# A change to a kernel

A Trainium2 kernel in raw Bass. Each change is traced through the code before it is run; then its result is given, and at the end why.

## The inputs

From the reference program:

~~~python
kernel_name = 'mk_decoder_postln_d1_seqx_r4_b4a2d5'
~~~

The reference program's inputs, by name, type and shape:

~~~text
x: float32 [32, 112, 256]
ctx_1024: float32 [32, 375, 256]
mask_Bx1xSxS2_bk1: bool [32, 1, 112, 375]
L0_attn_W: float32 [256, 256]
L0_xattn_Wq: float32 [256, 256]
L0_xattn_bq: float32 [256]
L0_xattn_Wk: float32 [256, 256]
L0_xattn_bk: float32 [256]
L0_xattn_Wv: float32 [256, 256]
L0_xattn_bv: float32 [256]
L0_xattn_Wo: float32 [256, 256]
L0_xattn_bo: float32 [256]
L0_ffn_Wr: float32 [256, 8]
L0_ffn_Wi: float32 [8, 256, 256]
L0_ffn_Wo: float32 [8, 256, 256]
~~~

## The kernel

This version passes the check below. Parts that the changes do not touch are left out, as marked.

~~~python
from contextlib import ExitStack
import concourse.bass as bass
from concourse import mybir
fp32, f32r, u8, u32 = mybir.dt.float32, mybir.dt.float32r, mybir.dt.uint8, mybir.dt.uint32
ALU = mybir.AluOpType
ACT = mybir.ActivationFunctionType
AX = mybir.AxisListType
BATCH, TOK, DIM, KEYS = 32, 112, 256, 375
HEADS, HEAD_DIM, EXPERTS = 16, 16, 8
KT = 3
KP = KEYS // KT
KEYS_EVEN = KEYS + KEYS % 2
DC = DIM // 128
PAIRS = 4
CHUNK_HEADS = 128 // HEAD_DIM
HEAD_ORDER = [CHUNK_HEADS * c + h for c in range(DC) for h in (0, 2, 4, 6, 1, 3, 5, 7)]
QUADS = HEADS // 4
SLOTS = HEADS + 4
BIG = 1e15
THRESH = 0.01
NEPS = 1e-5
SELF_SCALE = DIM ** -0.5
Q_SCALE = HEAD_DIM ** -0.5
RING = 4
TRING = 8
S_BANKS, T_BANKS, O_BANK, G_BANKS = (0, 1), (2, 3), 4, (5, 6, 7)
USES = [("x1T", 0, "G2"), ("m0", 1, "G1"), ("rb", 1, "O"), ("qT", 2, "G2"), ("K0", 3, "G0"), ("Wo", 4, "G1"), ("Sc", 5, "G2"),
# ... lines 28 to 30 left out
WEIGHT_USES = [("E0", 3, "G1"), ("E1", 9, "G0"), ("E2", 10, "G1"), ("E3", 14, "G0")]
STAGES = {"self": (2, ("Sc", "PT", "att")),
# ... lines 33 to 37 left out
EXPERTS_PER = 4
STAGE_OF = {use: stage for stage, (_, uses) in STAGES.items() for use in uses}
ALL_USES = sorted(USES + WEIGHT_USES, key=lambda use: use[1])
FIRST, LAST = -2, BATCH + 2
class Chain:
    def __init__(self, sem, names):
        self.sem, self.names, self.at = sem, list(names), 0
    def did(self, name):
        assert self.names[self.at] == name, (self.names[self.at], name)
        self.at = (self.at + 1) % len(self.names)
        return self.sem
    def to(self, name, at):
        return count(at, len(self.names), self.names.index(name) + 1)
def count(at, per, k):
    t, c = at
    return per * c + k if isinstance(t, int) else 2 * per * t + (per * c + k)
def turn(at, per):
    t, c = at
    turns = 16 * per * (c // 2 + 1)
    return turns if isinstance(t, int) else 16 * per * t + turns
def due(value):
    return not isinstance(value, int) or value > 0
def shift(at, by):
    return at[0], at[1] + by
def row(at):
    t, c = at
    return c if isinstance(t, int) else 2 * t + c
def active(stage, it):
    if stage == "weights":
        return 0 <= it + 1 < EXPERTS // EXPERTS_PER
    return 0 <= it + STAGES[stage][0] < BATCH
def previous_use(n, it):
    back, m, bank = 0, n - 1, ALL_USES[n][2]
    while it + back >= FIRST:
        while m >= 0:
            name = ALL_USES[m][0]
            if ALL_USES[m][2] == bank and active(STAGE_OF[name], it + back):
                return name, back + STAGES[STAGE_OF[name]][0]
            m -= 1
        back -= 1
        m = len(ALL_USES) - 1
    return None
def decoder_layer(nc, x, x_T, context_T, mask, attn_w_T, wq, bq, wk, bk, wv, bv, wo, bo, wr, wi_T, wout,
                  consts, out):
    ctx = ExitStack()
    with ctx:
        def sb(name, shape, dt=fp32):
            return ctx.enter_context(nc.sbuf_tensor(name, shape, dt))
        def sem(name):
            return ctx.enter_context(nc.semaphore(name))
        const_sb = sb("const_sb", [128, 128 + 2 + EXPERTS])
        ident = const_sb[:, 0:128]
        head_masks = const_sb[:, 128:130]
        expert_ids = const_sb[0:TOK, 130:130 + EXPERTS]
        ones = sb("ones", [128, TOK])
        wq_sb = sb("wq_sb", [128, DC, DIM])
        wk_hi, wk_lo = sb("wk_hi", [128, DC, DIM], f32r), sb("wk_lo", [128, DC, DIM], f32r)
        wv_hi, wv_lo = sb("wv_hi", [128, DC, DIM], f32r), sb("wv_lo", [128, DC, DIM], f32r)
        wo_sb = sb("wo_sb", [128, DC, DIM])
        w_sum = sb("w_sum", [TOK, DIM])
        bq_col = sb("bq_col", [128, DC])
# ... lines 99 to 111 left out
        mask_add = [sb(f"mask_add{k}", [TOK, KEYS]) for k in range(2)]
# ... lines 113 to 131 left out
        x1T = sb("x1T", [128, DC, TOK])
        ctx_hi = [sb(f"ctx_hi{k}", [128, DC, KEYS_EVEN], f32r) for k in range(2)]
        ctx_lo = [sb(f"ctx_lo{k}", [128, DC, KEYS_EVEN], f32r) for k in range(2)]
        k_hi = sb("k_hi", [128, DC, KEYS], f32r)
        k_lo = sb("k_lo", [128, DC, KEYS], f32r)
        attn_wT = k_lo[:, :, 0:DIM].bitcast(fp32)
        q_sb = sb("q_sb", [128, DC, TOK])
        q_hi = sb("q_hi", [128, DC, 2, TOK], f32r)
        q_lo = sb("q_lo", [128, DC, 2, TOK], f32r)
        stats = [sb(f"stats{n}", [TOK, 6]) for n in range(3)]
        moments = [sb(f"moments{n}", [TOK, 2]) for n in range(3)]
        minus_half = sb("minus_half", [TOK, 1])
        var_eps = [sb(f"var_eps{n}", [TOK, 1]) for n in range(3)]
        rstd = [sb(f"rstd{n}", [TOK, 1]) for n in range(3)]
        k_stack = [sb(f"k_stack{k}", [96, DC, PAIRS, KEYS_EVEN], f32r) for k in range(2)]
        q_stack = [sb(f"q_stack{k}", [96, DC, PAIRS, 2, TOK], f32r) for k in range(2)]
        v_sb = [sb(f"v_sb{k}", [KP, KT, HEADS // 2, 3, HEAD_DIM]) for k in range(2)]
        masked = sb("masked", [TOK, RING, KEYS])
        nmax = sb("nmax", [TOK, HEADS])
        probs = sb("probs", [TOK, RING, KEYS])
        probs_sum = [sb(f"probs_sum{k}", [TOK, HEADS]) for k in range(2)]
        probsT = sb("probsT", [KP, TRING, KT * TOK])
# ... lines 154 to 176 left out
        psum = ctx.enter_context(nc.psum_tensor("psum", [128, 8, 512], fp32))
        shared = dict(zip(("G0", "G1", "G2", "O"), G_BANKS + (O_BANK,)))
        bank_of = {name: psum[:, shared[bank], :] for name, _, bank in ALL_USES}
        o_bank = psum[:, O_BANK, :]
        consts_in, attn_w_in, weights_in = sem("consts_in"), sem("attn_w_in"), sem("weights_in")
        WEIGHTS = 9
# ... lines 183 to 186 left out
        k_stacked = [[sem(f"k_stacked{k}_{pair}") for pair in range(PAIRS)] for k in range(2)]
        q_stacked = [[sem(f"q_stacked{k}_{pair}") for pair in range(PAIRS)] for k in range(2)]
        out_written = [sem(f"out_written{k}") for k in range(2)]
        setup_dve, setup_pe = sem("setup_dve"), sem("setup_pe")
        setup_pool, waits_passed = sem("setup_pool"), sem("waits_passed")
        scores_ready, masked_ready = sem("scores_ready"), sem("masked_ready")
        probs_ready, probsT_ready = sem("probs_ready"), sem("probsT_ready")
        probsT_copied, pv_done = sem("probsT_copied"), sem("pv_done")
        pe_steps = {stage: Chain(sem(f"pe_{stage}"), [u for u, _, _ in ALL_USES if STAGE_OF[u] == stage])
                    for stage in ("self", "proj", "join", "moe", "weights")}
        act_steps = {stage: Chain(sem(f"act_{stage}"), names) for stage, names in (
            ("self", ["ctx_hi", "self_exp", "sparseT"]),
            ("proj", ["x1T", "q0", "q1", "k_hi0", "k_hi1"]),
            ("join", ["o_sb", "x2_hi", "gate_exp"]),
            ("weights", [f"we_hi{j}" for j in range(EXPERTS_PER)]))}
        dve_steps = {stage: Chain(sem(f"dve_{stage}"), names) for stage, names in (
            ("self", ["self_max", "self_nmax", "self_rsum", "self_p", "sparse", "vacuum", "sparse_den",
                      "vac_scaled", "sparse_r", "x_cas", "y1", "stats1", "moments1", "x1"]),
            ("proj", ["q_hi0", "q_hi1", "q_lo0", "q_lo1", "k_lo0", "k_lo1", "v0", "v1", "v2"]),
            ("attn", ["rden", "rden_wide"]),
            ("join", ["attnT", "y2", "stats2", "moments2", "x2", "x2_lo", "cross_logits", "gate_max",
                      "gate_r", "gate_p", "top_p", "top_i", "top_f", "gate_a", "gate_b", "gate"]),
            ("moe", [f"e{e}" for e in range(EXPERTS)] + ["stats3", "moments3", "out"]),
            ("weights", [f"we_lo{j}" for j in range(EXPERTS_PER)]))}
        pool_steps = {stage: Chain(sem(f"pool_{stage}"), names) for stage, names in (
            ("self", ["ctx_lo", "var1", "rstd1"]), ("proj", ["mask", "x1_bo"]), ("join", ["var2", "rstd2"]),
            ("moe", ["var3", "rstd3"]))}
        pe_self, pe_proj, pe_join, pe_moe, pe_weights = pe_steps.values()
        act_self, act_proj, act_join, act_weights = act_steps.values()
        dve_self, dve_proj, dve_attn, dve_join, dve_moe, dve_weights = dve_steps.values()
        pool_self, pool_proj, pool_join, pool_moe = pool_steps.values()
        taken = {"Sc": (act_steps, "self_exp"), "PT": (act_steps, "sparseT"),
                 "att": (dve_steps, "y1"), "x1T": (act_steps, "x1T"),
                 "qT": (act_steps, "q1"), "K0": (dve_steps, "k_lo0"),
                 "K1": (dve_steps, "k_lo1"), "V0": (dve_steps, "v0"), "V1": (dve_steps, "v1"), "V2": (dve_steps, "v2"),
                 "rb": (dve_steps, "attnT"), "Wo": (dve_steps, "y2"), "x2T": (dve_steps, "x2_lo"),
                 "lg": (dve_steps, "gate_max"), "m0": (dve_steps, "e1"), "m1": (dve_steps, "e3"),
                 "m2": (dve_steps, "e5"), "m3": (dve_steps, "e7")}
        for j in range(EXPERTS_PER):
            taken[f"E{j}"] = (dve_steps, f"we_lo{j}")
        def settle(eng):
            eng.sem_inc(waits_passed, 1)
        def run(eng, iteration):
            for it in range(FIRST, LAST + 1):
                iteration((0, it), it)
        def stages(it):
            return [active(stage, it) for stage in ("self", "proj", "attn", "join", "moe")]
        def batches(at):
            return *[shift(at, ahead) for ahead in (2, 1, 0, -1, -2)], at[1] % 2
        block = ctx.enter_context(nc.Block())
        @block.sync
        def _(sp):
            def load_x(at):
                k = at[1] % 2
                sp.dma_start(xT[k][:, :, :], x_T[row(at)]).then_inc(x_in[k], 16)
                sp.dma_start(x_sb[k][:, :], x[row(at)]).then_inc(x_in[k], 16)
            def load_context(at):
                k = at[1] % 2
                sp.dma_start(ctx_sb[k][:, :, :], context_T[row(at)]).then_inc(ctx_in[k], 16)
            def load_mask(at):
                k = at[1] % 2
                sp.dma_start(mask_u8[k][:, :], mask[row(at)]).then_inc(mask_in[k], 16)
# ... lines 249 to 263 left out
            def expert_weights(part):
                e = slice(part * EXPERTS_PER, (part + 1) * EXPERTS_PER)
                for dst, src in ((wiT, wi_T), (wout_sb, wout)):
                    sp.dma_start(dst[:, :, :, :], src[e].rearrange("e (c p) n -> p e c n", p=128))\
                      .then_inc(wi_in[part], 16)
            def iteration(at, it):
                own, proj, attn, join, moe = stages(it)
                s, p, a, o, m, k = batches(at)
                if active("self", it + 1):
                    if due(dve_self.to("x1", p)):
                        sp.wait_ge(dve_self.sem, dve_self.to("x1", p))
                    settle(sp)
                    load_x(shift(at, 3))
                    if due(act_self.to("ctx_hi", p)):
                        sp.wait_ge(act_self.sem, act_self.to("ctx_hi", p))
                    if due(pool_self.to("ctx_lo", p)):
                        sp.wait_ge(pool_self.sem, pool_self.to("ctx_lo", p))
                    load_context(shift(at, 3))
                if active("proj", it + 1) and it > FIRST:
                    if due(pool_proj.to("mask", a)):
                        sp.wait_ge(pool_proj.sem, pool_proj.to("mask", a))
                    settle(sp)
                    load_mask(shift(at, 2))
                if active("moe", it - 1):
                    sp.wait_ge(dve_moe.sem, dve_moe.to("out", shift(m, -1)))
                    settle(sp)
                    sp.dma_start(out[row(shift(m, -1))], out_sb[1 - k][:, :]).then_inc(out_written[1 - k], 16)
                if proj:
                    if due(count(o, HEADS, HEADS)):
                        sp.wait_ge(scores_ready, count(o, HEADS, HEADS))
                    settle(sp)
                    sp.wait_ge(dve_proj.sem, dve_proj.to("q_lo1", p))
                    settle(sp)
                    for n in range(PAIRS):
                        for g, part in enumerate((q_hi, q_hi, q_lo)):
                            sp.dma_start(q_stack[1 - k][32 * g:32 * g + 32, :, n, :, :].bitcast(fp32),
                                         part[32 * n:32 * n + 32, :, :, :].bitcast(fp32))\
                                           .then_inc(q_stacked[1 - k][n], 16)
                    sp.wait_ge(act_proj.sem, act_proj.to("k_hi1", p))
                    settle(sp)
                    sp.wait_ge(dve_proj.sem, dve_proj.to("k_lo1", p))
                    settle(sp)
                    for n in range(PAIRS):
                        for g, part in enumerate((k_hi, k_lo, k_hi)):
                            sp.dma_start(k_stack[1 - k][32 * g:32 * g + 32, :, n, 0:KEYS].bitcast(fp32),
                                         part[32 * n:32 * n + 32, :, :].bitcast(fp32))\
                                           .then_inc(k_stacked[1 - k][n], 16)
                if it == FIRST:
                    expert_weights(0)
                if it == FIRST + 1:
                    sp.wait_ge(pe_weights.sem, pe_weights.to("E3", p))
                    expert_weights(1)
            run(sp, iteration)
            for k in range(2):
                sp.wait_ge(out_written[k], 16 * BATCH // 2)
        @block.gpsimd
        def _(pool):
            nc.gpsimd.memset(minus_half[:, :], -0.5).then_inc(setup_pool, 1)
            pool.wait_ge(setup_pool, 1)
            pool.wait_ge(weights_in, 16 * WEIGHTS)
            def inverse_deviation(n, stage, batch):
                pool.wait_ge(dve_steps[stage].sem, dve_steps[stage].to(f"moments{n}", batch))
                settle(pool)
                nc.gpsimd.tensor_scalar(
                    var_eps[n - 1][:, :], moments[n - 1][:, 1:2], NEPS, None, ALU.add)\
                      .then_inc(pool_steps[stage].did(f"var{n}"), 1)
                pool.wait_ge(pool_steps[stage].sem, pool_steps[stage].to(f"var{n}", batch))
                nc.gpsimd.tensor_tensor(
                    rstd[n - 1][:, :], var_eps[n - 1][:, :], minus_half[:, :], ALU.pow)\
                      .then_inc(pool_steps[stage].did(f"rstd{n}"), 1)
            def iteration(at, it):
                own, proj, attn, join, moe = stages(it)
                s, p, a, o, m, k = batches(at)
                if proj:
                    pool.wait_ge(mask_in[1 - k], turn(p, 1))
                    if due(count(o, HEADS, HEADS)):
                        pool.wait_ge(masked_ready, count(o, HEADS, HEADS))
                    if active("moe", it - 1):
                        pool.wait_ge(dve_moe.sem, dve_moe.to("out", shift(m, -1)))
                    settle(pool)
                    nc.gpsimd.tensor_scalar(
                        mask_add[1 - k][:, :], mask_u8[1 - k][:, :],
                        BIG, None, ALU.mult).then_inc(pool_proj.did("mask"), 1)
                if join:
                    inverse_deviation(2, "join", o)
                if proj:
                    pool.wait_ge(dve_self.sem, dve_self.to("x1", p))
                    if join:
                        pool.wait_ge(dve_join.sem, dve_join.to("x2", o))
                    nc.gpsimd.tensor_tensor(
                        x1_bo[1 - k][:, :], x1[1 - k][:, :], bo_row[:, :], ALU.add)\
                          .then_inc(pool_proj.did("x1_bo"), 1)
                if own:
                    pool.wait_ge(dve_self.sem, dve_self.to("vac_scaled", s))
                    pool.wait_ge(act_self.sem, act_self.to("ctx_hi", s))
                    nc.gpsimd.tensor_tensor(
                        ctx_lo[k][:, :, :], ctx_sb[k][:, :, :], ctx_hi[k][:, :, :].bitcast(fp32), ALU.subtract)\
                          .then_inc(pool_self.did("ctx_lo"), 1)
                if own:
                    inverse_deviation(1, "self", s)
                if moe:
                    inverse_deviation(3, "moe", m)
            run(pool, iteration)
        @block.scalar
        def _(act):
            def iteration(at, it):
                own, proj, attn, join, moe = stages(it)
                s, p, a, o, m, k = batches(at)
                def exponent(a, n):
                    h = HEAD_ORDER[n]
                    act.wait_ge(masked_ready, count(a, HEADS, n + 1))
                    if due(count(a, HEADS, n - RING + 1)):
                        act.wait_ge(probsT_ready, count(a, HEADS, n - RING + 1))
                    nc.scalar.activation(probs[:, n % RING, :], masked[:, n % RING, :], ACT.Exp,
                                         bias=nmax[:, n:n + 1], scale=-1.0,
                                         accum_out=probs_sum[a[1] % 2][:, h:h + 1]).then_inc(probs_ready, 1)
                for n in range(SLOTS):
# ... lines 381 to 383 left out
                        act.wait_ge(pe_proj.sem, pe_proj.to("x1T", p))
# ... lines 385 to 399 left out
                    if attn and 3 <= n < HEADS + 3:
                        i = n - 3
                        act.wait_ge(probsT_ready, count(a, HEADS, i + 1))
                        if due(count(a, QUADS, i // 4 - 1)):
                            act.wait_ge(pv_done, count(a, QUADS, i // 4 - 1))
                        nc.scalar.activation(probsT[:, i % TRING, :], psum[0:KP, T_BANKS[i % 2], 0:KT * TOK],
                                             ACT.Copy).then_inc(probsT_copied, 1)
                    if attn and 0 < n < HEADS:
                        exponent(a, n)
                    if n == SLOTS - 1 and active("attn", it + 1):
                        exponent(p, 0)
                    if proj and n == 3:
                        act.wait_ge(pe_proj.sem, pe_proj.to("qT", p))
                        for c in range(DC):
                            nc.scalar.activation(
                                q_sb[:, c, :], bank_of["qT"][:, c * TOK:(c + 1) * TOK], ACT.Identity,
                                bias=bq_col[:, c:c + 1]).then_inc(act_proj.did(f"q{c}"), 1)
                    if own and n == 6:
                        act.wait_ge(dve_self.sem, dve_self.to("self_nmax", s))
                        nc.scalar.activation(
                            self_exp[:, :], bank_of["Sc"][0:TOK, 0:TOK], ACT.Exp, bias=self_nmax[:, :],
                            scale=SELF_SCALE, accum_out=self_sum[:, :]).then_inc(act_self.did("self_exp"), 1)
                    if proj and n in (4, 7):
                        c = (n - 4) // 3
                        act.wait_ge(pe_proj.sem, pe_proj.to(f"K{c}", p))
                        if c == 0 and attn:
                            act.wait_ge(scores_ready, count(a, HEADS, PAIRS))
                        nc.scalar.activation(
                            k_hi[:, c, :], bank_of[f"K{c}"][:, 0:KEYS], ACT.Identity, bias=bk_col[:, c:c + 1])\
                              .then_inc(act_proj.did(f"k_hi{c}"), 1)
                    if own and n == 12:
                        act.wait_ge(pe_self.sem, pe_self.to("PT", s))
                        nc.scalar.activation(
                            sparseT[:, :], bank_of["PT"][0:TOK, 0:TOK], ACT.Copy)\
# ... lines 434 to 444 left out
                    for name, slot, _ in WEIGHT_USES:
                        if active("weights", it) and name[0] == "E" and slot + 1 == n:
                            e = EXPERTS_PER * p[1] + int(name[1])
                            act.wait_ge(pe_weights.sem, pe_weights.to(name, p))
                            nc.scalar.activation(
                                we_hi[:, :, e * DIM:(e + 1) * DIM],
                                bank_of[name].rearrange("p (c n) -> p c n", c=DC),
                                ACT.Copy).then_inc(act_weights.did(f"we_hi{name[1]}"), 1)
            run(act, iteration)
        @block.vector
        def _(dve):
            for k in range(2):
                nc.vector.memset(v_sb[k][:, :, :, 1, :], 0.0)
                nc.vector.memset(k_stack[k][:, :, :, KEYS:KEYS_EVEN].bitcast(fp32), 0.0)
            nc.vector.memset(ones[:, :], 1.0).then_inc(setup_dve, 1)
            def split_weights(weights, done):
                for src, hi, lo in weights:
                    nc.vector.tensor_copy(hi[:, :, :], src[:, :, :]).then_inc(setup_dve, 1)
                for n, (src, hi, lo) in enumerate(weights):
                    dve.wait_ge(setup_dve, done + n + 1)
                    nc.vector.tensor_tensor(lo[:, :, :], src[:, :, :], hi[:, :, :].bitcast(fp32), ALU.subtract)\
                      .then_inc(setup_dve, 1)
            def low_product(j, w):
                dve.wait_ge(act_weights.sem, act_weights.to(f"we_hi{j}", w))
                e = EXPERTS_PER * w[1] + j
                nc.vector.tensor_tensor(
                    we_lo[:, :, e * DIM:(e + 1) * DIM], bank_of[f"E{j}"].rearrange("p (c n) -> p c n", c=DC),
                    we_hi[:, :, e * DIM:(e + 1) * DIM].bitcast(fp32), ALU.subtract)\
                  .then_inc(dve_weights.did(f"we_lo{j}"), 1)
            def iteration(at, it):
                own, proj, attn, join, moe = stages(it)
                s, p, a, o, m, k = batches(at)
                def head(a, n):
                    dve.wait_ge(scores_ready, count(a, HEADS, n + 1))
                    if due(count(a, HEADS, n - RING + 1)):
                        dve.wait_ge(probs_ready, count(a, HEADS, n - RING + 1))
                    if n == 0:
                        dve.wait_ge(pool_proj.sem, pool_proj.to("mask", a))
                    settle(dve)
                    k = a[1] % 2
                    nc.vector.tensor_tensor_reduce(
                        masked[:, n % RING, :], psum[0:TOK, S_BANKS[n % 2], 0:KEYS],
                        mask_add[k][:, :], 1.0, 3.0e38, ALU.add, ALU.min,
                        nmax[:, n:n + 1]).then_inc(masked_ready, 1)
                def expert(e):
                    dve.wait_ge(pe_moe.sem, pe_moe.to(f"m{e // 2}", m))
                    if e:
                        dve.wait_ge(dve_moe.sem, dve_moe.to(f"e{e - 1}", m))
                    else:
                        dve.wait_ge(dve_join.sem, dve_join.to("gate", m))
                        if due(dve_moe.to("out", shift(m, -1))):
                            dve.wait_ge(dve_moe.sem, dve_moe.to("out", shift(m, -1)))
                    nc.vector.scalar_tensor_tensor(
                        out=mix[:, :], in0=bank_of[f"m{e // 2}"][0:TOK, (e % 2) * DIM:(e % 2 + 1) * DIM],
                        scalar=gate[k][:, e:e + 1], in1=mix[:, :] if e else x2[k][:, :],
                        op0=ALU.mult, op1=ALU.add).then_inc(dve_moe.did(f"e{e}"), 1)
                def low_keys(c):
                    dve.wait_ge(act_proj.sem, act_proj.to(f"k_hi{c}", p))
                    nc.vector.scalar_tensor_tensor(
                        out=k_lo[:, c, :], in0=bank_of[f"K{c}"][:, 0:KEYS], scalar=bk_col[:, c:c + 1],
                        in1=k_hi[:, c, :].bitcast(fp32), op0=ALU.add, op1=ALU.subtract)\
                          .then_inc(dve_proj.did(f"k_lo{c}"), 1)
                def values(j):
                    dve.wait_ge(pe_proj.sem, pe_proj.to(f"V{j}", p))
                    nc.vector.tensor_tensor(
                        v_sb[1 - k][:, j, :, 0:3:2, :],
                        bank_of[f"V{j}"][0:KP, 0:DIM].rearrange("p (h e d) -> p h e d", e=2, d=HEAD_DIM),
                        bv_row[0:KP, :].rearrange("p (h e d) -> p h e d", e=2, d=HEAD_DIM), ALU.add)\
                          .then_inc(dve_proj.did(f"v{j}"), 1)
                for n in range(SLOTS):
                    if it == FIRST and n == 13:
                        dve.wait_ge(setup_pe, 1)
                        nc.vector.tensor_copy(w_sum[:, :], psum[0:TOK, 2, 0:DIM]).then_inc(setup_dve, 1)
                    if attn and 1 < n < HEADS:
                        head(a, n)
                    if n == 1 and active("moe", it - 1):
                        dve.wait_ge(pool_moe.sem, pool_moe.to("rstd3", shift(m, -1)))
                        if due(turn(shift(m, -2), 1)):
                            dve.wait_ge(out_written[k], turn(shift(m, -2), 1))
                        nc.vector.tensor_scalar(
                            out_sb[1 - k][:, :], mix[:, :], moments[2][:, 0:1], rstd[2][:, :],
                            ALU.subtract, ALU.mult).then_inc(dve_moe.did("out"), 1)
                    if n == 2 and join:
                        dve.wait_ge(pe_join.sem, pe_join.to("rb", o))
                        dve.wait_ge(act_join.sem, act_join.to("o_sb", o))
                        nc.vector.tensor_tensor(
                            attnT[:, :], o_sb[:, :], bank_of["rb"][:, 0:DC * TOK], ALU.mult)\
                              .then_inc(dve_join.did("attnT"), 1)
                    if n == 3 and moe:
                        expert(0)
                        expert(1)
                    if n == 4 and proj:
                        dve.wait_ge(act_proj.sem, act_proj.to("q1", p))
                        if attn:
                            dve.wait_ge(scores_ready, count(a, HEADS, PAIRS))
                        for half in range(2):
                            nc.vector.tensor_scalar(
                                q_hi[:, :, half, :], q_sb[:, :, :], head_masks[:, half:half + 1], None, ALU.mult)\
                                  .then_inc(dve_proj.did(f"q_hi{half}"), 1)
                    if n == 5 and proj:
                        for half in range(2):
                            dve.wait_ge(dve_proj.sem, dve_proj.to("q_hi1", p))
                            nc.vector.scalar_tensor_tensor(
                                out=q_lo[:, :, half, :], in0=q_sb[:, :, :],
                                scalar=head_masks[:, half:half + 1],
                                in1=q_hi[:, :, half, :].bitcast(fp32), op0=ALU.mult, op1=ALU.subtract)\
                                  .then_inc(dve_proj.did(f"q_lo{half}"), 1)
                    if n == 5:
                        if join:
                            dve.wait_ge(pe_join.sem, pe_join.to("Wo", o))
                            dve.wait_ge(pool_proj.sem, pool_proj.to("x1_bo", o))
                            nc.vector.tensor_tensor(
                                y2[:, :], bank_of["Wo"][0:TOK, 0:DIM], x1_bo[1 - k][:, :], ALU.add)\
# ... lines 558 to 689 left out
                    if n == 18:
# ... lines 691 to 710 left out
                            nc.vector.tensor_copy(top_f[:, :], top_i[:, :])\
                              .then_inc(dve_join.did("top_f"), 1)
                        if moe:
                            expert(EXPERTS - 1)
                        if active("attn", it + 1):
                            head(p, 0)
                        if join:
                            dve.wait_ge(dve_join.sem, dve_join.to("top_f", o))
                            nc.vector.tensor_scalar(
                                gate_a[:, :], expert_ids, top_f[:, 0:1], top_p[:, 0:1],
                                ALU.is_equal, ALU.mult).then_inc(dve_join.did("gate_a"), 1)
                            nc.vector.tensor_scalar(
                                gate_b[:, :], expert_ids, top_f[:, 1:2], top_p[:, 1:2],
                                ALU.is_equal, ALU.mult).then_inc(dve_join.did("gate_b"), 1)
                        if proj:
                            values(2)
                        if moe:
                            dve.wait_ge(dve_moe.sem, dve_moe.to(f"e{EXPERTS - 1}", m))
                            nc.vector.bn_stats(stats[2][:, :], mix[:, :]).then_inc(dve_moe.did("stats3"), 1)
                        if join:
# ... lines 731 to 733 left out
                              .then_inc(dve_join.did("gate"), 1)
                        if moe:
                            dve.wait_ge(dve_moe.sem, dve_moe.to("stats3", m))
                            settle(dve)
                            nc.vector.bn_aggr(moments[2][:, :], stats[2][:, :])\
                              .then_inc(dve_moe.did("moments3"), 1)
                    if n == SLOTS - 1:
                        if active("attn", it + 1):
                            head(p, 1)
                    for name, slot, _ in WEIGHT_USES:
                        if active("weights", it) and name[0] == "E" and min(slot + 2, SLOTS - 1) == n:
                            low_product(int(name[1]), p)
                if it == FIRST:
                    dve.wait_ge(weights_in, 16 * WEIGHTS)
                    split_weights(((wk_sb, wk_hi, wk_lo), (wv_sb, wv_hi, wv_lo)), 2)
# ... lines 749 to 758 left out
        def _(pe):
            pe.wait_ge(consts_in, 16)
            def sum_attn_w():
                pe.wait_ge(setup_dve, 1)
                pe.wait_ge(attn_w_in, 16)
                for c in range(DC):
                    mm = nc.tensor.matmul(psum[0:TOK, 2, 0:DIM], ones[:, :], attn_wT[:, c, :],
                                          start=(c == 0), stop=(c == DC - 1))
                mm.then_inc(setup_pe, 1)
            def iteration(at, it):
                own, proj, attn, join, moe = stages(it)
                s, p, a, o, m, k = batches(at)
                def scores(a, n):
                    k = a[1] % 2
                    if n < PAIRS:
                        pe.wait_ge(q_stacked[k][n], turn(a, 3))
                        pe.wait_ge(k_stacked[k][n], turn(a, 3))
                    if due(count(a, HEADS, n - 1)):
                        pe.wait_ge(masked_ready, count(a, HEADS, n - 1))
                    c, pair, odd = HEAD_ORDER[n] // CHUNK_HEADS, HEAD_ORDER[n] % CHUNK_HEADS // 2, HEAD_ORDER[n] % 2
                    nc.tensor.matmul(psum[0:TOK, S_BANKS[n % 2], 0:KEYS_EVEN], q_stack[k][:, c, pair, odd, :],
                                     k_stack[k][:, c, pair, :], start=True, stop=True)\
                                       .then_inc(scores_ready, 1)
                def transpose_probs(n):
                    pe.wait_ge(probs_ready, count(a, HEADS, n + 1))
                    if due(count(a, HEADS, n - 1)):
                        pe.wait_ge(probsT_copied, count(a, HEADS, n - 1))
                    for j in range(KT):
                        mm = nc.tensor.transpose(psum[0:KP, T_BANKS[n % 2], j * TOK:(j + 1) * TOK],
                                                 probs[:, n % RING, j * KP:(j + 1) * KP], ident[0:TOK, 0:TOK])
                    mm.then_inc(probsT_ready, 1)
                def weigh_values(quad):
                    c, odd = quad // 2, quad % 2
                    pe.wait_ge(probsT_copied, count(a, HEADS, 4 * quad + 4))
                    if quad == 0:
                        pe.wait_ge(dve_proj.sem, dve_proj.to("v2", a))
                        if due(dve_join.to("attnT", o)):
                            pe.wait_ge(dve_join.sem, dve_join.to("attnT", o))
                    for t in range(KT):
                        for j in range(4):
# ... lines 799 to 826 left out
                        pe.wait_ge(act_proj.sem, act_proj.to("x1T", p))
# ... lines 828 to 897 left out
                                     for x_part, w_part in ((hi, w_hi), (hi, w_lo), (lo, w_hi))]
                            for n, (c, x_part, w_part) in enumerate(parts):
                                mm = nc.tensor.matmul(bank[0:TOK, 0:width], x_part[:, c, :], w_part[:, c, :],
                                                      start=(n == 0), stop=(n == len(parts) - 1))
                    return mm
                for n in range(SLOTS):
                    if attn and 0 < n < HEADS - 1:
                        scores(a, n + 1)
                    if n >= SLOTS - 2 and active("attn", it + 1):
                        scores(p, n - (SLOTS - 2))
                    if attn and 2 <= n < HEADS + 2:
                        transpose_probs(n - 2)
                    for u, (name, slot, _) in enumerate(ALL_USES):
                        if slot != n or not active(STAGE_OF[name], it):
                            continue
                        before = previous_use(u, it)
                        if before:
                            steps, step = taken[before[0]]
                            pe.wait_ge(steps[STAGE_OF[before[0]]].sem, steps[STAGE_OF[before[0]]].to(step, shift(at, before[1])))
                        product(name, bank_of[name]).then_inc(pe_steps[STAGE_OF[name]].did(name), 1)
                    if it == FIRST and n == 12:
                        sum_attn_w()
                    if attn and n >= 7 and (n - 7) % 4 == 0:
                        weigh_values((n - 7) // 4)
                if it == FIRST:
                    pe.wait_ge(weights_in, 16 * WEIGHTS)
            run(pe, iteration)
_INS = [("x", "x"), ("ctx_1024", "context_T"), ("mask_Bx1xSxS2_bk1", "mask"), ("L0_attn_W", "attn_w_T"),
# ... lines 926 to 928 left out
def kernel(**inputs):
# ... lines 930 to 934 left out
    for name, short in _INS:
# ... lines 936 to 939 left out
            arrays["in_x_T"] = np.ascontiguousarray(a.reshape(BATCH, TOK, DC, 128).transpose(0, 3, 2, 1))
        if name == "ctx_1024":
            a = np.pad(a.reshape(BATCH, KEYS, DC, 128), ((0, 0), (0, 1), (0, 0), (0, 0)))
            a = np.ascontiguousarray(a.transpose(0, 3, 2, 1))
        if name in ("L0_attn_W", "L0_ffn_Wi"):
            a = np.ascontiguousarray(a.swapaxes(-1, -2))
        arrays[f"in_{short}"] = a
    consts = np.zeros((128, 128 + 2 + EXPERTS), np.float32)
    consts[:, 0:128] = np.eye(128, dtype=np.float32)
    for half in range(2):
        rows = np.arange(128) // HEAD_DIM % 2 == half
        consts[rows, 128 + half] = -Q_SCALE
    consts[:, 130:] = np.arange(EXPERTS, dtype=np.float32)
    arrays["in_consts"] = consts
    for key, a in arrays.items():
        args[key[3:]] = nc.dram_tensor(key, a.shape, mybir.dt.from_np(a.dtype), kind="ExternalInput").ap()
    out = nc.dram_tensor("out_dram", (BATCH, TOK, DIM), fp32, kind="ExternalOutput").ap()
    decoder_layer(nc, **args, out=out)
    r = run_bass_kernel_spmd(nc, [arrays], core_ids=[0])
    return r.results[0]["out_dram"]
~~~

## The check

Each version is built for the chip and then run in the instruction-level simulator with its race detector on. The run must end, and the outputs must be finite and agree with the reference within bounds. A version can fail by a data race, a semaphore race, a deadlock, NaN or inf, wrong values, a read of memory that it has not written, or a refusal by the build. The simulator fills memory that was never written with NaN and refuses most reads of bytes that still belong to an earlier tile.

## Change 1, to the kernel above

~~~diff
--- before.py
+++ after.py
@@ -85,10 +85,9 @@
             return ctx.enter_context(nc.sbuf_tensor(name, shape, dt))
         def sem(name):
             return ctx.enter_context(nc.semaphore(name))
-        const_sb = sb("const_sb", [128, 128 + 2 + EXPERTS])
+        const_sb = sb("const_sb", [128, 128 + EXPERTS])
         ident = const_sb[:, 0:128]
-        head_masks = const_sb[:, 128:130]
-        expert_ids = const_sb[0:TOK, 130:130 + EXPERTS]
+        expert_ids = const_sb[0:TOK, 128:128 + EXPERTS]
         ones = sb("ones", [128, TOK])
         wq_sb = sb("wq_sb", [128, DC, DIM])
         wk_hi, wk_lo = sb("wk_hi", [128, DC, DIM], f32r), sb("wk_lo", [128, DC, DIM], f32r)
@@ -135,16 +134,15 @@
         k_hi = sb("k_hi", [128, DC, KEYS], f32r)
         k_lo = sb("k_lo", [128, DC, KEYS], f32r)
         attn_wT = k_lo[:, :, 0:DIM].bitcast(fp32)
-        q_sb = sb("q_sb", [128, DC, TOK])
-        q_hi = sb("q_hi", [128, DC, 2, TOK], f32r)
-        q_lo = sb("q_lo", [128, DC, 2, TOK], f32r)
+        q_hi = sb("q_hi", [128, DC, TOK], f32r)
+        q_lo = sb("q_lo", [128, DC, TOK], f32r)
         stats = [sb(f"stats{n}", [TOK, 6]) for n in range(3)]
         moments = [sb(f"moments{n}", [TOK, 2]) for n in range(3)]
         minus_half = sb("minus_half", [TOK, 1])
         var_eps = [sb(f"var_eps{n}", [TOK, 1]) for n in range(3)]
         rstd = [sb(f"rstd{n}", [TOK, 1]) for n in range(3)]
-        k_stack = [sb(f"k_stack{k}", [96, DC, PAIRS, KEYS_EVEN], f32r) for k in range(2)]
-        q_stack = [sb(f"q_stack{k}", [96, DC, PAIRS, 2, TOK], f32r) for k in range(2)]
+        k_stack = [sb(f"k_stack{k}", [128, DC, PAIRS, KEYS_EVEN], f32r) for k in range(2)]
+        q_stack = [sb(f"q_stack{k}", [128, DC, PAIRS, TOK], f32r) for k in range(2)]
         v_sb = [sb(f"v_sb{k}", [KP, KT, HEADS // 2, 3, HEAD_DIM]) for k in range(2)]
         masked = sb("masked", [TOK, RING, KEYS])
         nmax = sb("nmax", [TOK, HEADS])
@@ -196,13 +194,13 @@
                     for stage in ("self", "proj", "join", "moe", "weights")}
         act_steps = {stage: Chain(sem(f"act_{stage}"), names) for stage, names in (
             ("self", ["ctx_hi", "self_exp", "sparseT"]),
-            ("proj", ["x1T", "q0", "q1", "k_hi0", "k_hi1"]),
+            ("proj", ["x1T", "q_hi0", "q_hi1", "k_hi0", "k_hi1"]),
             ("join", ["o_sb", "x2_hi", "gate_exp"]),
             ("weights", [f"we_hi{j}" for j in range(EXPERTS_PER)]))}
         dve_steps = {stage: Chain(sem(f"dve_{stage}"), names) for stage, names in (
             ("self", ["self_max", "self_nmax", "self_rsum", "self_p", "sparse", "vacuum", "sparse_den",
                       "vac_scaled", "sparse_r", "x_cas", "y1", "stats1", "moments1", "x1"]),
-            ("proj", ["q_hi0", "q_hi1", "q_lo0", "q_lo1", "k_lo0", "k_lo1", "v0", "v1", "v2"]),
+            ("proj", ["q_lo0", "q_lo1", "k_lo0", "k_lo1", "v0", "v1", "v2"]),
             ("attn", ["rden", "rden_wide"]),
             ("join", ["attnT", "y2", "stats2", "moments2", "x2", "x2_lo", "cross_logits", "gate_max",
                       "gate_r", "gate_p", "top_p", "top_i", "top_f", "gate_a", "gate_b", "gate"]),
@@ -217,7 +215,7 @@
         pool_self, pool_proj, pool_join, pool_moe = pool_steps.values()
         taken = {"Sc": (act_steps, "self_exp"), "PT": (act_steps, "sparseT"),
                  "att": (dve_steps, "y1"), "x1T": (act_steps, "x1T"),
-                 "qT": (act_steps, "q1"), "K0": (dve_steps, "k_lo0"),
+                 "qT": (dve_steps, "q_lo1"), "K0": (dve_steps, "k_lo0"),
                  "K1": (dve_steps, "k_lo1"), "V0": (dve_steps, "v0"), "V1": (dve_steps, "v1"), "V2": (dve_steps, "v2"),
                  "rb": (dve_steps, "attnT"), "Wo": (dve_steps, "y2"), "x2T": (dve_steps, "x2_lo"),
                  "lg": (dve_steps, "gate_max"), "m0": (dve_steps, "e1"), "m1": (dve_steps, "e3"),
@@ -292,12 +290,14 @@
                     if due(count(o, HEADS, HEADS)):
                         sp.wait_ge(scores_ready, count(o, HEADS, HEADS))
                     settle(sp)
+                    if it == -1:
+                        sp.wait_ge(setup_pool, 5)
                     sp.wait_ge(dve_proj.sem, dve_proj.to("q_lo1", p))
                     settle(sp)
                     for n in range(PAIRS):
                         for g, part in enumerate((q_hi, q_hi, q_lo)):
-                            sp.dma_start(q_stack[1 - k][32 * g:32 * g + 32, :, n, :, :].bitcast(fp32),
-                                         part[32 * n:32 * n + 32, :, :, :].bitcast(fp32))\
+                            sp.dma_start(q_stack[1 - k][g:128:4, :, n, :].bitcast(fp32),
+                                         part[32 * n:32 * n + 32, :, :].bitcast(fp32))\
                                            .then_inc(q_stacked[1 - k][n], 16)
                     sp.wait_ge(act_proj.sem, act_proj.to("k_hi1", p))
                     settle(sp)
@@ -305,7 +305,7 @@
                     settle(sp)
                     for n in range(PAIRS):
                         for g, part in enumerate((k_hi, k_lo, k_hi)):
-                            sp.dma_start(k_stack[1 - k][32 * g:32 * g + 32, :, n, 0:KEYS].bitcast(fp32),
+                            sp.dma_start(k_stack[1 - k][g:128:4, :, n, 0:KEYS].bitcast(fp32),
                                          part[32 * n:32 * n + 32, :, :].bitcast(fp32))\
                                            .then_inc(k_stacked[1 - k][n], 16)
                 if it == FIRST:
@@ -319,7 +319,10 @@
         @block.gpsimd
         def _(pool):
             nc.gpsimd.memset(minus_half[:, :], -0.5).then_inc(setup_pool, 1)
-            pool.wait_ge(setup_pool, 1)
+            for k in range(2):
+                nc.gpsimd.memset(k_stack[k][:, :, :, :].bitcast(fp32), 0.0).then_inc(setup_pool, 1)
+                nc.gpsimd.memset(q_stack[k][:, :, :, :].bitcast(fp32), 0.0).then_inc(setup_pool, 1)
+            pool.wait_ge(setup_pool, 5)
             pool.wait_ge(weights_in, 16 * WEIGHTS)
             def inverse_deviation(n, stage, batch):
                 pool.wait_ge(dve_steps[stage].sem, dve_steps[stage].to(f"moments{n}", batch))
@@ -343,7 +346,7 @@
                     settle(pool)
                     nc.gpsimd.tensor_scalar(
                         mask_add[1 - k][:, :], mask_u8[1 - k][:, :],
-                        BIG, None, ALU.mult).then_inc(pool_proj.did("mask"), 1)
+                        -BIG / Q_SCALE, None, ALU.mult).then_inc(pool_proj.did("mask"), 1)
                 if join:
                     inverse_deviation(2, "join", o)
                 if proj:
@@ -410,10 +413,12 @@
                         exponent(p, 0)
                     if proj and n == 3:
                         act.wait_ge(pe_proj.sem, pe_proj.to("qT", p))
+                        if attn:
+                            act.wait_ge(scores_ready, count(a, HEADS, CHUNK_HEADS))
                         for c in range(DC):
                             nc.scalar.activation(
-                                q_sb[:, c, :], bank_of["qT"][:, c * TOK:(c + 1) * TOK], ACT.Identity,
-                                bias=bq_col[:, c:c + 1]).then_inc(act_proj.did(f"q{c}"), 1)
+                                q_hi[:, c, :], bank_of["qT"][:, c * TOK:(c + 1) * TOK], ACT.Identity,
+                                bias=bq_col[:, c:c + 1]).then_inc(act_proj.did(f"q_hi{c}"), 1)
                     if own and n == 6:
                         act.wait_ge(dve_self.sem, dve_self.to("self_nmax", s))
                         nc.scalar.activation(
@@ -455,7 +460,6 @@
         def _(dve):
             for k in range(2):
                 nc.vector.memset(v_sb[k][:, :, :, 1, :], 0.0)
-                nc.vector.memset(k_stack[k][:, :, :, KEYS:KEYS_EVEN].bitcast(fp32), 0.0)
             nc.vector.memset(ones[:, :], 1.0).then_inc(setup_dve, 1)
             def split_weights(weights, done):
                 for src, hi, lo in weights:
@@ -484,7 +488,7 @@
                     k = a[1] % 2
                     nc.vector.tensor_tensor_reduce(
                         masked[:, n % RING, :], psum[0:TOK, S_BANKS[n % 2], 0:KEYS],
-                        mask_add[k][:, :], 1.0, 3.0e38, ALU.add, ALU.min,
+                        mask_add[k][:, :], -Q_SCALE, 3.0e38, ALU.add, ALU.min,
                         nmax[:, n:n + 1]).then_inc(masked_ready, 1)
                 def expert(e):
                     dve.wait_ge(pe_moe.sem, pe_moe.to(f"m{e // 2}", m))
@@ -504,6 +508,12 @@
                         out=k_lo[:, c, :], in0=bank_of[f"K{c}"][:, 0:KEYS], scalar=bk_col[:, c:c + 1],
                         in1=k_hi[:, c, :].bitcast(fp32), op0=ALU.add, op1=ALU.subtract)\
                           .then_inc(dve_proj.did(f"k_lo{c}"), 1)
+                def low_queries(c):
+                    dve.wait_ge(act_proj.sem, act_proj.to(f"q_hi{DC - 1}", p))
+                    nc.vector.scalar_tensor_tensor(
+                        out=q_lo[:, c, :], in0=bank_of["qT"][:, c * TOK:(c + 1) * TOK], scalar=bq_col[:, c:c + 1],
+                        in1=q_hi[:, c, :].bitcast(fp32), op0=ALU.add, op1=ALU.subtract)\
+                          .then_inc(dve_proj.did(f"q_lo{c}"), 1)
                 def values(j):
                     dve.wait_ge(pe_proj.sem, pe_proj.to(f"V{j}", p))
                     nc.vector.tensor_tensor(
@@ -515,8 +525,9 @@
                     if it == FIRST and n == 13:
                         dve.wait_ge(setup_pe, 1)
                         nc.vector.tensor_copy(w_sum[:, :], psum[0:TOK, 2, 0:DIM]).then_inc(setup_dve, 1)
-                    if attn and 1 < n < HEADS:
+                    if attn and 1 < n < HEADS and n % 2 == 0:
                         head(a, n)
+                        head(a, n + 1)
                     if n == 1 and active("moe", it - 1):
                         dve.wait_ge(pool_moe.sem, pool_moe.to("rstd3", shift(m, -1)))
                         if due(turn(shift(m, -2), 1)):
@@ -534,21 +545,8 @@
                         expert(0)
                         expert(1)
                     if n == 4 and proj:
-                        dve.wait_ge(act_proj.sem, act_proj.to("q1", p))
-                        if attn:
-                            dve.wait_ge(scores_ready, count(a, HEADS, PAIRS))
-                        for half in range(2):
-                            nc.vector.tensor_scalar(
-                                q_hi[:, :, half, :], q_sb[:, :, :], head_masks[:, half:half + 1], None, ALU.mult)\
-                                  .then_inc(dve_proj.did(f"q_hi{half}"), 1)
-                    if n == 5 and proj:
-                        for half in range(2):
-                            dve.wait_ge(dve_proj.sem, dve_proj.to("q_hi1", p))
-                            nc.vector.scalar_tensor_tensor(
-                                out=q_lo[:, :, half, :], in0=q_sb[:, :, :],
-                                scalar=head_masks[:, half:half + 1],
-                                in1=q_hi[:, :, half, :].bitcast(fp32), op0=ALU.mult, op1=ALU.subtract)\
-                                  .then_inc(dve_proj.did(f"q_lo{half}"), 1)
+                        for c in range(DC):
+                            low_queries(c)
                     if n == 5:
                         if join:
                             dve.wait_ge(pe_join.sem, pe_join.to("Wo", o))
@@ -714,6 +712,7 @@
                             expert(EXPERTS - 1)
                         if active("attn", it + 1):
                             head(p, 0)
+                            head(p, 1)
                         if join:
                             dve.wait_ge(dve_join.sem, dve_join.to("top_f", o))
                             nc.vector.tensor_scalar(
@@ -737,9 +736,6 @@
                             settle(dve)
                             nc.vector.bn_aggr(moments[2][:, :], stats[2][:, :])\
                               .then_inc(dve_moe.did("moments3"), 1)
-                    if n == SLOTS - 1:
-                        if active("attn", it + 1):
-                            head(p, 1)
                     for name, slot, _ in WEIGHT_USES:
                         if active("weights", it) and name[0] == "E" and min(slot + 2, SLOTS - 1) == n:
                             low_product(int(name[1]), p)
@@ -768,17 +764,19 @@
             def iteration(at, it):
                 own, proj, attn, join, moe = stages(it)
                 s, p, a, o, m, k = batches(at)
-                def scores(a, n):
+                def scores(a, pair):
                     k = a[1] % 2
-                    if n < PAIRS:
-                        pe.wait_ge(q_stacked[k][n], turn(a, 3))
-                        pe.wait_ge(k_stacked[k][n], turn(a, 3))
-                    if due(count(a, HEADS, n - 1)):
-                        pe.wait_ge(masked_ready, count(a, HEADS, n - 1))
-                    c, pair, odd = HEAD_ORDER[n] // CHUNK_HEADS, HEAD_ORDER[n] % CHUNK_HEADS // 2, HEAD_ORDER[n] % 2
-                    nc.tensor.matmul(psum[0:TOK, S_BANKS[n % 2], 0:KEYS_EVEN], q_stack[k][:, c, pair, odd, :],
-                                     k_stack[k][:, c, pair, :], start=True, stop=True)\
-                                       .then_inc(scores_ready, 1)
+                    if pair < PAIRS:
+                        pe.wait_ge(q_stacked[k][pair], turn(a, 3))
+                        pe.wait_ge(k_stacked[k][pair], turn(a, 3))
+                    if due(count(a, HEADS, 2 * pair)):
+                        pe.wait_ge(masked_ready, count(a, HEADS, 2 * pair))
+                    for odd in range(2):
+                        rows = slice(64 * odd, 64 * odd + 64)
+                        nc.tensor.matmul(psum[0:TOK, S_BANKS[odd], 0:KEYS_EVEN],
+                                         q_stack[k][rows, pair // PAIRS, pair % PAIRS, :],
+                                         k_stack[k][rows, pair // PAIRS, pair % PAIRS, :], start=True, stop=True,
+                                         tile_position=(64 * odd, 0)).then_inc(scores_ready, 1)
                 def transpose_probs(n):
                     pe.wait_ge(probs_ready, count(a, HEADS, n + 1))
                     if due(count(a, HEADS, n - 1)):
@@ -901,10 +899,10 @@
                                                       start=(n == 0), stop=(n == len(parts) - 1))
                     return mm
                 for n in range(SLOTS):
-                    if attn and 0 < n < HEADS - 1:
-                        scores(a, n + 1)
-                    if n >= SLOTS - 2 and active("attn", it + 1):
-                        scores(p, n - (SLOTS - 2))
+                    if attn and n % 2 and n < HEADS - 1:
+                        scores(a, (n + 1) // 2)
+                    if n == SLOTS - 2 and active("attn", it + 1):
+                        scores(p, 0)
                     if attn and 2 <= n < HEADS + 2:
                         transpose_probs(n - 2)
                     for u, (name, slot, _) in enumerate(ALL_USES):
@@ -943,13 +941,13 @@
             a = np.ascontiguousarray(a.transpose(0, 3, 2, 1))
         if name in ("L0_attn_W", "L0_ffn_Wi"):
             a = np.ascontiguousarray(a.swapaxes(-1, -2))
+        if short in ("wq", "wk", "bq", "bk"):
+            heads = a.reshape(a.shape[:-1] + (HEADS, HEAD_DIM))
+            a = np.ascontiguousarray(heads[..., HEAD_ORDER, :].reshape(a.shape))
         arrays[f"in_{short}"] = a
-    consts = np.zeros((128, 128 + 2 + EXPERTS), np.float32)
+    consts = np.zeros((128, 128 + EXPERTS), np.float32)
     consts[:, 0:128] = np.eye(128, dtype=np.float32)
-    for half in range(2):
-        rows = np.arange(128) // HEAD_DIM % 2 == half
-        consts[rows, 128 + half] = -Q_SCALE
-    consts[:, 130:] = np.arange(EXPERTS, dtype=np.float32)
+    consts[:, 128:] = np.arange(EXPERTS, dtype=np.float32)
     arrays["in_consts"] = consts
     for key, a in arrays.items():
         args[key[3:]] = nc.dram_tensor(key, a.shape, mybir.dt.from_np(a.dtype), kind="ExternalInput").ap()
~~~

### Trace

1. Inventory, in diff order.
- `const_sb` loses two columns; `head_masks` goes; `expert_ids` moves to columns 128:136.
- `q_sb` goes; `q_hi`/`q_lo` lose the half axis; `k_stack`/`q_stack` get 128 partitions, `q_stack` loses its half axis.
- `act_proj` and `dve_proj` chains renamed or shortened; `taken["qT"]` becomes DVE `q_lo1`.
- SP: a wait for `setup_pool` 5 at `it == -1`; stack DMAs write partitions `g:128:4`.
- Pool: four memsets of the stacks; mask factor `-BIG / Q_SCALE`.
- ACT: writes `q_hi` directly, after a wait for `scores_ready` at `CHUNK_HEADS`.
- DVE: pad memset removed, reduce scale `-Q_SCALE`, new `low_queries`, heads taken two at a time, `head(p, 1)` moved to n = 18.
- PE: `scores` by pair, two 64-row matmuls with `tile_position`; new slots.
- Host: columns of wq, wk, bq, bk permuted; smaller consts.

2. Constants. Host array and tile are both 136 wide, ids at 128 on both sides. The host fill `consts[:, 128:]` covers 8 columns. `expert_ids` matches.

3. Space. `q_sb` frees 896 bytes, the two q tiles 1792, the two `q_stack` 7168. `k_stack` keeps its bytes per partition. It shrinks.

4. Do the rows of the two stacks agree? Row 4i+g holds source partition 32n+i. Rows 0..63 are i = 0..15, the pair's first head; rows 64..127 are i = 16..31, the second. For g = 0, 1, 2 the products are hi·hi, hi·lo, lo·hi. The slice `g:128:4` gives 32 rows (1, 5, ..., 125 for g = 1), equal to the source. The partition step is in dim 0; the Trainium skill warns for DMA only about later dims that step partitions, and its one-row rule is for compute operands. Contraction operands are contiguous slices 0:64 and 64:128. This agrees.

5. Who writes rows with g = 3, and column 375? The stack DMAs never do. Pool's memsets cover all 128 partitions of both parities, incrementing `setup_pool` to 1+4 = 5. The first stack DMA is at it = -1, where `proj` becomes active (-1+1 = 0). SP waits for 5 there, before both q and k DMAs, and stays behind it later. PE reads after `q_stacked`/`k_stacked`, so the zeros reach it through that chain. Pool itself waits for 5; Pool's printed waits come after all five increments. The removed DVE pad memset is covered.

6. Head order. Position n of the permuted columns holds `HEAD_ORDER[n]`. Pair j, half odd is chunk j//4, block j%4, position 2j+odd = n. `exponent` stores its sum at `h = HEAD_ORDER[n]`, so slot n means the same head as before. Both q and k, and their biases, are permuted; wv is not. `weigh_values` is partly left out, but its input order is unchanged. The reshape depends on the raw array's last axis being 256; the lines that prepare `a` are partly left out.

7. Scale. Old: -Q·s + BIG·m. New: (s - BIG/Q·m)·(-Q) = -Q·s + BIG·m, with Q = 0.25, if the scale follows op0. The old scale of 1.0 does not show the order; the Trainium skill does not say. The mask factor 4e15 is chosen for exactly that order. The minimum and `scale=-1.0` in exp then fit.

8. PSUM. Pair j writes banks 0 and 1. The wait is `masked_ready` at 2j: pair 0 waits for all 16 heads of the earlier batch, pair 1 for 2, pair 7 for 14. Both readers of both banks are done. The matmuls are in different row tiles, but the Trainium skill forbids only a shared bank; they use 0 and 1. 376 fp32 columns are 1504 bytes, within one bank. Eight pairs: pair 0 at n = 18, pairs 1..7 at n = 1, 3, ..., 13; 16 increments. The skill states that matmuls complete in program order, so counts are sound. `tile_position=(64, 0)` matches start partition 64.

9. Overwrite of `q_hi` and `k_hi` while DMAs still read them? ACT waits for `count(a, HEADS, 8)`, pairs 0..3, each of which waited for its `q_stacked` and `k_stacked` at turn(a,3), all three DMAs. The later k wait of 4 now covers only pairs 0 and 1. Is `k_stacked[2]` left open? ACT passed the stronger wait at n = 3, before `k_hi0` at n = 4, so pairs 2 and 3 are covered. `q_lo` and `k_lo` follow ACT's hi steps. At it = -1 no earlier DMA exists. Closed.

10. Reuse of `qT` bank. ACT reads both chunks; `low_queries` waits for `q_hi1` before its first read, so the engines do not meet in the bank. `Sc` waits for `q_lo1`. One PSUM input each, legal.

11. Does the stronger ACT wait close a cycle? At n = 3 ACT has issued exponents 0..3 and copy 0 ahead of it. Pair 3 is at the head of PE slot 5, needing masked 6. Heads 4 and 5 are at DVE slot 4, ahead of `low_queries`; they need exponents 0 and 1 and pair 2 (PE slot 3, masked 4, DVE slot 2). PE slot 4's `transpose_probs(2)` needs copy 1, done at ACT slot 3. `transpose_probs(3)` and `Sc` come after pair 3 in slot 5. `Wo` needs e1, DVE slot 3. `attnT` at DVE slot 2 needs `o_sb`; its ACT slot is left out, so its placement cannot be checked. No printed line closes a cycle.

12. Does the pairing stall elsewhere? Heads 14 and 15 at DVE slot 14 need pair 7 (PE slot 13, masked 14 from slot 12) and exponents up to 11. At n = 18, `head(p, 1)` needs pair 0, issued at the start of PE slot 18 on masked 16, and probs up to exponent 13 of the earlier batch. Pair 0's stacks depend on k_lo1, already earlier on DVE. Neither wait points forward.

13. Ring reuse. `head(n)` writes `masked[n%4]` and `nmax[n]` after `probs_ready` n-3, so exponent n-4 has read. For the next batch's head 1, count 14 of the old batch covers exponent 13 and its nmax column 1. SP overwrites a stack only after 16 scores of the batch two earlier. Chain order q_lo0, q_lo1, k_lo0 fits `did`, with q_lo at slot 4.

14. Forecast: no fault is found. The riskiest new access is ACT's write of `q_hi`, and of `k_hi` behind it, over bytes the stack DMAs read; `act.wait_ge(scores_ready, count(a, HEADS, CHUNK_HEADS))` closes it. Remaining doubt lies in the hidden `o_sb` slot, the order of scale in the reduce, and acceptance of f32r row tiles.

Verdict before the run: it passes the check (chance of passing: 85 in 100).

### Result

The version passed the check. It also gave the right result on a Trainium2 chip.

## Why change 1 passed

A near version failed with a data race:

~~~text
PsumBankConflict: PSUM bank conflict (core 0): DVE READ(psum) and the earlier Activation READ(psum) both use PSUM bank 7, partitions 0-31, and nothing orders them: the earlier instruction is Activation instruction #7 and engine DVE is only synchronized with Activation instructions through #6.
Prior Instruction I-2342 : ACT Activation out=[dt.float32r@q_hi_set+112:[[224, 128], [1, 112]]] in=[dt.float32@psum_set+3696:[[4096, 128], [1, 112]], dt.float32@bq_col_set+1:[[2, 128], [1, 1]], 1, 0] func=ActivationFunctionType.Identity  update:S[act_proj]++1
[cut]
~~~

From that version to this one:

~~~diff
--- before.py
+++ after.py
@@ -291,4 +291,6 @@
                         sp.wait_ge(scores_ready, count(o, HEADS, HEADS))
                     settle(sp)
+                    if it == -1:
+                        sp.wait_ge(setup_pool, 5)
                     sp.wait_ge(dve_proj.sem, dve_proj.to("q_lo1", p))
                     settle(sp)
@@ -318,5 +320,8 @@
         def _(pool):
             nc.gpsimd.memset(minus_half[:, :], -0.5).then_inc(setup_pool, 1)
-            pool.wait_ge(setup_pool, 1)
+            for k in range(2):
+                nc.gpsimd.memset(k_stack[k][:, :, :, :].bitcast(fp32), 0.0).then_inc(setup_pool, 1)
+                nc.gpsimd.memset(q_stack[k][:, :, :, :].bitcast(fp32), 0.0).then_inc(setup_pool, 1)
+            pool.wait_ge(setup_pool, 5)
             pool.wait_ge(weights_in, 16 * WEIGHTS)
             def inverse_deviation(n, stage, batch):
@@ -456,6 +461,4 @@
             for k in range(2):
                 nc.vector.memset(v_sb[k][:, :, :, 1, :], 0.0)
-                nc.vector.memset(k_stack[k][:, :, :, :].bitcast(fp32), 0.0)
-                nc.vector.memset(q_stack[k][:, :, :, :].bitcast(fp32), 0.0)
             nc.vector.memset(ones[:, :], 1.0).then_inc(setup_dve, 1)
             def split_weights(weights, done):
@@ -507,5 +510,5 @@
                           .then_inc(dve_proj.did(f"k_lo{c}"), 1)
                 def low_queries(c):
-                    dve.wait_ge(act_proj.sem, act_proj.to(f"q_hi{c}", p))
+                    dve.wait_ge(act_proj.sem, act_proj.to(f"q_hi{DC - 1}", p))
                     nc.vector.scalar_tensor_tensor(
                         out=q_lo[:, c, :], in0=bank_of["qT"][:, c * TOK:(c + 1) * TOK], scalar=bq_col[:, c:c + 1],
~~~

The easiest place to break was the `qT` bank. "G2" is bank 7 by `G_BANKS = (5, 6, 7)`. ACT reads the `qT` product there in two instructions per batch, as before, now writing `q_hi[:, c, :]` with steps `q_hi0` and `q_hi1`. DVE reads the same bank again in `low_queries`, because `q_lo` is now formed straight from PSUM.

The near version waited for `q_hi{c}`. Its `low_queries(0)` could then start after `q_hi0`, while ACT was still reading chunk 1. The message names that: the ACT input starts at 3696 = 7·512 + 112, its output at `q_hi_set+112`, and DVE "is only synchronized with Activation instructions through #6" while this one is #7. The columns differ and both accesses are reads, yet they meet in one bank. The rule comes from the message and from the Trainium skill's PSUM page: two engines may not use one bank × quadrant at once, reads against reads included.

In this version `dve.wait_ge(act_proj.sem, act_proj.to(f"q_hi{DC - 1}", p))` makes DVE wait for both ACT reads before its first one. In the passing kernel before the change DVE read `q_sb` in SBUF, so it had no read of the `qT` product in this bank to order against ACT's. The other lines that differ from the near version move the stack memsets to Pool; the message does not concern them.

The trace in hindsight. The forecast was right. Step 10 decided it: `low_queries` waits for `q_hi1` "before its first read, so the engines do not meet in the bank". Step 14 nevertheless ranked the `q_hi` and `k_hi` overwrite as riskiest; the near run shows the bank was the place that broke.

Step 11 has a false label: "needs copy 1, done at ACT slot 3". `transpose_probs(2)` waits for count 1, which is copy 0 (i = 0); copy 1 is in ACT slot 4. Its conclusion stands.

Steps 11 (`o_sb`) and 12 ("already earlier on DVE", for `k_lo1`) rest on left-out lines; step 7 assumed where the scale applies. The simulator pass settles those doubts and the build's acceptance of the row tiles; the separate chip run gave the right result.

To carry over. When a change makes a second engine read a PSUM bank × quadrant that another engine reads in several instructions, check that each such pair of reads is ordered, for example by making its first read wait for the last of those instructions in the bank × quadrant, not just for the one with the same columns.
